# A change to a kernel

A Trainium2 kernel in raw Bass. Each change is traced through the code before it is run; then its result is given, and at the end why.

## The inputs

From the reference program:

~~~python
kernel_name = 'mk_prb_d1_jaxref_r4_c44b06'
~~~

The reference program's inputs, by name, type and shape:

~~~text
L0_attn_x: float32 [2, 2048, 256]
L0_attn_W_Q: float32 [16, 64, 256]
L0_attn_b_Q: float32 [16, 64]
L0_attn_W_K: float32 [16, 64, 256]
L0_attn_b_K: float32 [16, 64]
L0_attn_W_V: float32 [16, 64, 256]
L0_attn_b_V: float32 [16, 64]
L0_attn_W_O: float32 [16, 256, 64]
L0_attn_b_O: float32 [256]
L0_ffn_router_weight: float32 [32, 256]
L0_ffn_e_score_correction_bias: float32 [32]
L0_ffn_gate_up_proj: float32 [32, 256, 256]
L0_ffn_down_proj: float32 [32, 256, 128]
L0_ffn_shared_gate: float32 [512, 256]
L0_ffn_shared_up: float32 [512, 256]
L0_ffn_shared_down: float32 [256, 512]
~~~

## The kernel

This version passes the check below. Parts that the changes do not touch are left out, as marked.

~~~python
from contextlib import ExitStack
import concourse.bass as bass
from concourse import mybir
F32 = mybir.dt.float32
F32R = mybir.dt.float32r
BF16 = mybir.dt.bfloat16
U32 = mybir.dt.uint32
ALU = mybir.AluOpType
ACT = mybir.ActivationFunctionType
AX = mybir.AxisListType
P = 128
B, T, D = 2, 2048, 256
TOK = B * T
NT = TOK // P
DK = D // P
H, DH = 16, 64
E, K = 32, 8
I, SI = 128, 512
CAP = 512
LIMIT, SCALE, EPS = 7.0, 2.5, 1e-5
CH = 512
NC = TOK // CH
TPC = CH // P
NS = T // P
SLOTS = E * CAP
def wait_pos(eng, sem, value):
    if not isinstance(value, int) or value > 0:
        eng.wait_ge(sem, value)
def wait_apart(eng, sem, value, passed):
    if isinstance(value, int):
        wait_pos(eng, sem, value)
    else:
        eng.wait_ge(sem, value)
        eng.sem_inc(passed, 1)
class Memory:
    def __init__(self, nc, stack, tag):
        self.nc, self.stack, self.tag = nc, stack, tag
    def sb(self, name, shape, dt=F32):
        return self.stack.enter_context(self.nc.sbuf_tensor(f"{self.tag}_{name}", shape, dt))
    def ps(self, name, shape, dt=F32):
        return self.stack.enter_context(self.nc.psum_tensor(f"{self.tag}_{name}", shape, dt))
    def sem(self, name):
        return self.stack.enter_context(self.nc.semaphore(f"{self.tag}_{name}"))
    def sems(self, name, n):
        return [self.sem(f"{name}{i}") for i in range(n)]
def project_and_route(nc, io, scr, keep, ahead):
    with ExitStack() as stack:
# ... lines 48 to 61 left out
        bv = m.sb("bv", [P, H * DH])
        bo = m.sb("bo", [P, D])
        eb = m.sb("eb", [P, E])
        stats = m.sb("stats", [P, NT, 6])
        moments = m.sb("moments", [P, NT, 2])
        veps = m.sb("veps", [P, NT])
        minus_half = m.sb("minus_half", [P, NT])
        rstd = m.sb("rstd", [P, NT])
        score = m.sb("score", [P, NT, E])
        mask = m.sb("mask", [P, NT, E])
        weight = m.sb("weight", [P, NT, E])
        key = m.sb("key", [P, NT, E])
        ebase = m.sb("ebase", [P, NT, E])
        tables = m.sb("tables", [P, 2, NT, E])
        ta, tb = tables[:, 0, :, :], tables[:, 1, :, :]
        maskb = m.sb("maskb", [P, NT * E], BF16)
        top = m.sb("top", [P, NT, K])
        wsum = m.sb("wsum", [P, NT])
        earlier = m.sb("earlier", [P, P], BF16)
        onesb = m.sb("onesb", [P, P], BF16)
        stage_i = m.sb("stage_i", [P, 2, K], U32)
        part_hi = m.sb("part_hi", [P, 4, CH], F32R)
        part_lo = m.sb("part_lo", [P, 4, CH], F32R)
        zeros = m.sb("zeros", [P, 1024])[:, :]
        v_rows = part_hi[:, :, :].bitcast(F32)
        silu_g = score[:, :, :].rearrange("p t e -> p (t e)").rearrange("p (u c) -> p u c", c=CH)
        hid = tables[:, :, :, :].rearrange("p a t e -> p (a t e)").rearrange("p (u c) -> p u c", c=CH)
        stage_x = ebase[:, 0:2 * D // E, :].rearrange("p t e -> p (t e)").rearrange("p (q d) -> p q d", d=D)
        qk_sums = ahead["xe"][:, :, 0:CH // D, :].rearrange("p q t d -> p q (t d)")
        score_T = qk_sums[0:E, :, :]
        base = key[:, :, :].rearrange("p t e -> p (t e)").rearrange("p (t d) -> p t d", d=D)
        x_loaded = m.sems("x_loaded", 4)
        wr_loaded = m.sem("wr_loaded")
        weights_loaded = m.sem("weights_loaded")
        zero_made = m.sem("zero_made")
        zero_stored = m.sem("zero_stored")
        consts_made = m.sem("consts_made")
# ... lines 99 to 129 left out
        base_stored = m.sem("base_stored")
        sp_waits, pool_waits = m.sem("sp_waits"), m.sem("pool_waits")
        block = stack.enter_context(nc.Block())
        XG = NT // 4
        ZR = SLOTS // P // 4
        N_WEIGHTS = 11
        ROUTED = 2
        ZEROS_FIRST = 10
        COUNTS_AT = 7
# ... lines 139 to 142 left out
        def _(sp):
            sp.dma_start(wr[:, :, :], io["wr"]).then_inc(wr_loaded, 16)
            for g in range(4):
                sp.dma_start(x_sb[:, g * XG:(g + 1) * XG, :],
                             io["x"][g * XG * P:(g + 1) * XG * P, :].rearrange("(t p) d -> p t d", p=P)
                             ).then_inc(x_loaded[g], 16)
            for dst, src in ((wq, io["wq"]), (wk, io["wk"]), (wv, io["wv"]), (wg, io["wg"]),
                             (wu, io["wu"]), (wd, io["wd"])):
                sp.dma_start(dst[:, :, :], src).then_inc(weights_loaded, 16)
            sp.dma_start(bq[:, :], io["bq"]).then_inc(weights_loaded, 16)
            sp.dma_start(bk[:, :], io["bk"]).then_inc(weights_loaded, 16)
            sp.dma_start(bv[:, :], io["bv"].partition_broadcast(P)).then_inc(weights_loaded, 16)
            sp.dma_start(bo[:, :], io["bo"].partition_broadcast(P)).then_inc(weights_loaded, 16)
            sp.dma_start(eb[:, :], io["eb"].partition_broadcast(P)).then_inc(weights_loaded, 16)
            sp.wait_ge(zero_made, 1)
            def zero_rows(g):
                sp.dma_start(scr["xbuf"].rearrange("(g p r) d -> g p (r d)", p=P, r=4)[g], zeros
                             ).then_inc(zero_stored, 16)
            for g in range(ZEROS_FIRST):
                zero_rows(g)
            sp.dma_start(scr["ye"][SLOTS:SLOTS + P, :], zeros[:, 0:D]).then_inc(zero_stored, 16)
            def store_qk(c):
                for n, u, is_key, pair in qk_units(c):
                    dst = scr["k"].rearrange("(x a) t -> a x t", a=2) if is_key else scr["q"]
                    wait_apart(sp, qk_lo, n + 1, sp_waits)
                    for part, src in ((0, part_hi), (1, part_lo)):
                        sp.dma_start(dst[part, pair * P:(pair + 1) * P, bass.ds(c * CH, CH)],
                                     src[:, u % 4, :].bitcast(F32)).then_inc(qk_stored[u % 4], 16)
                    if isinstance(n, int) and n % 3 == 2:
                        zero_rows(ZEROS_FIRST + n // 3)
            for c in range(ROUTED):
                store_qk(c)
            for g in range(ZEROS_FIRST + ROUTED * H // 3, ZR):
                zero_rows(g)
            with sp.Fori(0, NC) as c:
                wait_apart(sp, base_done, c + 1, sp_waits)
                sp.dma_start(scr["base"][:, bass.ds(c * TPC, TPC), :], base[:, :, :]).then_inc(base_stored, 16)
            with sp.Fori(ROUTED, NC) as c:
                store_qk(c)
            for t in range(NT):
                for half in range(2):
                    n = 2 * t + half
                    wait_apart(sp, v_summed, n + 1, sp_waits)
                    sp.dma_start(scr["v"][half * 8:half * 8 + 8, :, t, :].rearrange("h p c -> p h c"),
                                 v_rows[:, n % 4, :].rearrange("p (h c) -> p h c", c=DH)
                                 ).then_inc(v_stored[n % 4], 16)
            for q in range(2):
                sp.wait_ge(scattered[q], NT // 2 * K * 16)
            for e in range(2):
                load_expert(sp, io, scr, ahead, e, e)
            for n in range(4):
                sp.wait_ge(qk_stored[n], NC * H // 4 * 32)
            for n in range(4):
                sp.wait_ge(v_stored[n], 2 * NT // 4 * 16)
            sp.wait_ge(base_stored, NC * 16)
            sp.wait_ge(zero_stored, (ZR + 1) * 16)
        @block.gpsimd
        def _(pool):
            ident = keep["ident"]
            nc.gpsimd.memset(ident[:, :], 0.0)
            nc.gpsimd.memset(earlier[:, :], 1.0)
            nc.gpsimd.memset(onesb[:, :], 1.0)
            nc.gpsimd.memset(minus_half[:, :], -0.5).then_inc(pool_step, 1)
            pool.wait_ge(pool_step, 1)
            nc.gpsimd.affine_select(out=ident[:, :], in_=ident[:, :], compare_op=ALU.not_equal, fill=1.0,
                                    base=0, pattern=[[-1, P]], channel_multiplier=1)
            nc.gpsimd.affine_select(out=earlier[:, :], in_=earlier[:, :], compare_op=ALU.is_gt, fill=0.0,
                                    base=0, pattern=[[1, P]], channel_multiplier=-1)
            nc.gpsimd.iota(ebase[:, :, :], pattern=[[0, NT], [CAP, E]], base=1, channel_multiplier=0,
                           allow_small_or_imprecise_dtypes=True).then_inc(consts_made, 1)
            for g in range(4):
                tiles = slice(g * XG, (g + 1) * XG)
                wait_apart(pool, moments_done, g + 1, pool_waits)
                nc.gpsimd.tensor_scalar(veps[:, tiles], moments[:, tiles, 1], EPS, None, ALU.add
                                        ).then_inc(pool_step, 1)
                wait_apart(pool, pool_step, g + 2, pool_waits)
                nc.gpsimd.tensor_tensor(rstd[:, tiles], veps[:, tiles], minus_half[:, tiles], ALU.pow
                                        ).then_inc(rstd_done, 1)
            for c in range(ROUTED):
                for n, u, is_key, pair in qk_units(c):
                    pool.wait_ge(qk_sum, n + 1)
                    nc.gpsimd.tensor_tensor(part_lo[:, u % 4, :], qk_sums[:, u % 2, :],
                                            part_hi[:, u % 4, :].bitcast(F32), ALU.subtract).then_inc(qk_lo, 1)
            pool.wait_ge(index_done, 1)
            pool.wait_ge(zero_stored, (ZR + 1) * 16)
            def scatter(i):
                for q in range(2):
                    wait_apart(pool, scattered[q], i * (K * 16), pool_waits)
                    nc.gpsimd.tensor_copy(stage_i[:, q, :], keep["index"][:, bass.ds(2 * i + q, 1), :]
                                          .rearrange("p a k -> p (a k)"))
                    nc.gpsimd.tensor_copy(stage_x[:, q, :], xn[:, bass.ds(2 * i + q, 1), :]
                                          .rearrange("p a d -> p (a d)")).then_inc(staged, 1)
                    wait_apart(pool, staged, 2 * i + q + 1, pool_waits)
                    for k in range(K):
                        nc.gpsimd.indirect_dma_start(
                            out=scr["xbuf"][:, :],
                            out_offset=bass.IndirectOffsetOnAxis(ap=stage_i[:, q, k:k + 1], axis=0),
                            in_=stage_x[:, q, :], in_offset=None,
                            bounds_check=SLOTS - 1, oob_is_err=False).then_inc(scattered[q], 16)
            scatter(0)
            with pool.Fori(1, NT // 2) as i:
                scatter(i)
            for q in range(2):
                pool.wait_ge(scattered[q], NT // 2 * K * 16)
        @block.scalar
        def _(act):
            def sigmoid(c):
                act.wait_ge(logits_done, c + 1)
                wait_pos(act, scores_turned, c - 1)
                nc.scalar.activation(score_T[:, c % 2, :], ps[0:E, 6 + c % 2, :], ACT.Sigmoid
                                     ).then_inc(sigmoid_done, 1)
            for c in range(NC):
                for n in (2 * c, 2 * c + 1):
                    act.wait_ge(xt_ready, n + 1)
                    nc.scalar.copy(xnT[:, n % 2, c * CH:(c + 1) * CH], ps[:, n % 4, :]).then_inc(xnT_done, 1)
                if c:
                    sigmoid(c - 1)
            sigmoid(NC - 1)
            for half in range(2):
                act.wait_ge(scores_turned, (half + 1) * NC // 2)
                nc.scalar.copy(score[:, half * 16:half * 16 + 16, :],
                               ps[:, 4 + half, :].rearrange("p (t e) -> p t e", e=E)).then_inc(score_done, 1)
            def qk_high(c):
                for n, u, is_key, pair in qk_units(c):
                    bias = (bk if is_key else bq)[:, pair:pair + 1]
                    act.wait_ge(qk_ready, n + 1)
                    wait_pos(act, qk_stored[u % 4], (c * 4 + u // 4) * 32)
                    nc.scalar.activation(part_hi[:, u % 4, :], ps[:, 4 + u % 4, :], ACT.Identity, bias=bias
                                         ).then_inc(qk_hi, 1)
                    if isinstance(c, int):
                        wait_pos(act, qk_lo, n - 1)
                        nc.scalar.activation(qk_sums[:, u % 2, :], ps[:, 4 + u % 4, :], ACT.Identity, bias=bias
                                             ).then_inc(qk_sum, 1)
            for c in range(ROUTED):
                qk_high(c)
            with act.Fori(0, NC) as c:
                for u in range(4):
                    act.wait_ge(gu_ready, c * 4 + u + 1)
                    nc.scalar.activation(silu_g[:, u % 2, :], ps[:, 2 * (u % 2), :], ACT.Silu
                                         ).then_inc(silu_done, 1)
            with act.Fori(ROUTED, NC) as c:
                qk_high(c)
        @block.vector
        def _(dve):
# ... lines 287 to 304 left out
            steps = [0]
            def link(ins):
                steps[0] += 1
                ins.then_inc(route_step, 1)
                dve.wait_ge(route_step, steps[0])
            dve.wait_ge(xn_done, NC)
            dve.wait_ge(weights_loaded, N_WEIGHTS * 16)
            link(nc.vector.tensor_tensor(x_sb[:, :, :], x_sb[:, :, :],
                                         bo[:, :].unsqueeze(1).to_broadcast([P, NT, D]), ALU.add))
            dve.wait_ge(score_done, 2)
            link(nc.vector.tensor_tensor(key[:, :, :], score[:, :, :],
                                         eb[:, :].unsqueeze(1).to_broadcast([P, NT, E]), ALU.add))
            for t in range(NT):
                last = nc.vector.max(top[:, t, :], key[:, t, :])
            link(last)
            for t in range(NT):
                last = nc.vector.match_replace(ta[:, t, :], top[:, t, :], key[:, t, :], -3.0e38)
            link(last)
            nc.vector.tensor_tensor(maskb[:, :].rearrange("p (t e) -> p t e", e=E), ta[:, :, :], key[:, :, :],
                                    ALU.not_equal).then_inc(mask_done, 1)
            link(nc.vector.tensor_tensor(mask[:, :, :], ta[:, :, :], key[:, :, :], ALU.not_equal))
            link(nc.vector.tensor_tensor(weight[:, :, :], score[:, :, :], mask[:, :, :], ALU.mult))
            link(nc.vector.tensor_reduce(wsum[:, :], weight[:, :, :], AX.X, ALU.add))
            link(nc.vector.tensor_scalar(wsum[:, :], wsum[:, :], 1e-20, None, ALU.add))
            link(nc.vector.reciprocal(wsum[:, :], wsum[:, :]))
            link(nc.vector.tensor_tensor(weight[:, :, :], weight[:, :, :],
                                         wsum[:, :].unsqueeze(2).to_broadcast([P, NT, E]), ALU.mult))
            nc.vector.tensor_scalar(weight[:, :, :], weight[:, :, :], SCALE, None, ALU.mult)
            dve.wait_ge(counts_done, 1)
            counts = ps[:, 2:4, :].rearrange("p b (t e) -> p (b t) e", e=E)
            within = ps[:, 0:2, :].rearrange("p b (t e) -> p (b t) e", e=E)
            link(nc.vector.tensor_copy(ta[:, :, :], counts))
            a, b = ta, tb
            for s in (1, 2, 4, 8, 16):
                nc.vector.tensor_copy(b[:, 0:s, :], a[:, 0:s, :])
                link(nc.vector.tensor_tensor(b[:, s:NT, :], a[:, s:NT, :], a[:, 0:NT - s, :], ALU.add))
                a, b = b, a
            link(nc.vector.tensor_tensor(b[:, :, :], counts, a[:, :, :], ALU.subtract))
            nc.vector.tensor_tensor(a[:, :, :], within, b[:, :, :], ALU.subtract).then_inc(counts_read, 1)
            dve.wait_ge(counts_read, 1)
            link(nc.vector.scalar_tensor_tensor(out=b[:, :, :], in0=a[:, :, :], scalar=float(CAP),
                                                in1=mask[:, :, :], op0=ALU.is_lt, op1=ALU.mult))
            dve.wait_ge(consts_made, 1)
            link(nc.vector.tensor_tensor(a[:, :, :], a[:, :, :], ebase[:, :, :], ALU.add))
            link(nc.vector.tensor_tensor(key[:, :, :], a[:, :, :], b[:, :, :], ALU.mult))
            for t in range(NT):
                last = nc.vector.max(top[:, t, :], key[:, t, :])
            link(last)
            rows = ta[:, 0:K, :].rearrange("p k e -> p (k e)")
            flat = top[:, :, :].rearrange("p t k -> p (t k)")
            link(nc.vector.tensor_scalar(rows, flat, 0.0, float(SLOTS + 1), ALU.is_equal, ALU.mult))
            nc.vector.scalar_tensor_tensor(out=keep["index"][:, :, :].rearrange("p t k -> p (t k)"), in0=rows,
                                           scalar=-1.0, in1=flat, op0=ALU.add, op1=ALU.add
                                           ).then_inc(index_done, 1)
            dve.wait_ge(index_done, 1)
            for k in range(K):
                link(nc.vector.tensor_tensor(ta[:, :, :], key[:, :, :],
                                             top[:, :, k:k + 1].to_broadcast([P, NT, E]), ALU.is_equal))
                link(nc.vector.tensor_tensor(tb[:, :, :], ta[:, :, :], weight[:, :, :], ALU.mult))
                nc.vector.tensor_reduce(keep["gain"][:, :, k:k + 1], tb[:, :, :], AX.X, ALU.add)
            def shared(c):
                for u in range(4):
                    dve.wait_ge(silu_done, c * 4 + u + 1)
                    if u == 0:
                        wait_pos(dve, down_ready, c)
                    nc.vector.tensor_tensor(hid[:, u, :], silu_g[:, u % 2, :], ps[:, 2 * (u % 2) + 1, :],
                                            ALU.mult).then_inc(hid_done, 1)
                dve.wait_ge(down_ready, c + 1)
                wait_pos(dve, base_stored, c * 16)
                for h in range(2):
                    last = nc.vector.tensor_tensor(base[:, 2 * h:2 * h + 2, :],
                                                   ps[:, 4 + h, :].rearrange("p (t d) -> p t d", d=D),
                                                   x_sb[:, bass.ds(c * TPC + 2 * h, 2), :], ALU.add)
                last.then_inc(base_done, 1)
            shared(0)
# ... lines 380 to 382 left out
            with dve.Fori(ROUTED, NC) as c:
                for n, u, is_key, pair in qk_units(c):
                    bias = (bk if is_key else bq)[:, pair:pair + 1]
                    dve.wait_ge(qk_hi, n + 1)
                    nc.vector.scalar_tensor_tensor(out=part_lo[:, u % 4, :], in0=ps[:, 4 + u % 4, :], scalar=bias,
                                                   in1=part_hi[:, u % 4, :].bitcast(F32), op0=ALU.add,
                                                   op1=ALU.subtract).then_inc(qk_lo, 1)
            for u in range(4):
                dve.wait_ge(qk_stored[u], NC * H // 4 * 32)
            for n in range(2 * NT):
                dve.wait_ge(v_ready, n + 1)
                wait_pos(dve, v_stored[n % 4], (n // 4) * 16)
                nc.vector.tensor_tensor(v_rows[:, n % 4, :], ps[:, n % 4, :],
                                        bv[:, (n % 2) * 512:(n % 2 + 1) * 512], ALU.add).then_inc(v_summed, 1)
        @block.tensor
        def _(pe):
# ... lines 399 to 500 left out
def run_experts(nc, io, scr, keep, ahead, start):
    with ExitStack() as stack:
        m = Memory(nc, stack, "ex")
        ps = m.ps("ps", [P, 8, CH])
        CT = CAP // P
# ... lines 506 to 523 left out
        stored = m.sems("stored", 2)
        sp_waits, pool_waits = m.sem("sp_waits"), m.sem("pool_waits")
        block = stack.enter_context(nc.Block())
        @block.sync
        def _(sp):
            def load(i):
                for q in range(2):
                    e = 2 * i + q
                    wait_apart(sp, turned, 2 * i + q - 1, sp_waits)
                    wait_apart(sp, gu_ready, 2 * i + q - 1, sp_waits)
                    wait_apart(sp, dn_kept, 2 * i + q - 1, sp_waits)
                    load_expert(sp, io, scr, ahead, e, q)
            for part in range(2):
                load_k(sp, scr, start, 0, 0, 0, part)
            load_q(sp, scr, start, 0, 0, 0)
            with sp.Fori(1, E // 2) as i:
                load(i)
        @block.gpsimd
        def _(pool):
            def store(i):
                for q in range(2):
                    e = 2 * i + q
                    wait_apart(pool, ye_done, 2 * i + q + 1, pool_waits)
                    pool.dma_start(scr["ye"][bass.ds(e * CAP, CAP), :].rearrange("(t p) d -> p t d", p=P),
                                   ye[:, q, :, :]).then_inc(stored[q], 16)
            with pool.Fori(0, E // 2) as i:
                store(i)
            for q in range(2):
                pool.wait_ge(stored[q], E // 2 * 16)
        @block.scalar
        def _(act):
            def turn(i, q):
                n = 2 * i + q
                act.wait_ge(turned, n + 1)
                nc.scalar.copy(xeT[:, q, :, :], ps[:, 0:2, :]).then_inc(xeT_done, 1)
            def down(i, q):
                n = 2 * i + q
                act.wait_ge(down_ready, n + 1)
                wait_pos(act, stored[q], i * 16)
                nc.scalar.copy(ye[:, q, :, :].rearrange("p t d -> p (t d)"),
                               ps[:, 2:4, :].rearrange("p b c -> p (b c)")).then_inc(ye_done, 1)
            def silu(i, q):
                n = 2 * i + q
                act.wait_ge(gate_done, n + 1)
                nc.scalar.activation(silu_g[:, q, :], gate[:, q, :], ACT.Silu).then_inc(silu_done, 1)
            for q in range(2):
                turn(0, q)
                silu(0, q)
            def both(i):
                for q in range(2):
                    turn(i, q)
                    down(i - 1, q)
                    silu(i, q)
            both(1)
            with act.Fori(2, E // 2) as i:
                both(i)
            for q in range(2):
                down(E // 2 - 1, q)
        @block.vector
        def _(dve):
            def hidden(i):
                for q in range(2):
                    n = 2 * i + q
                    dve.wait_ge(gu_ready, n + 1)
                    wait_pos(dve, down_ready, n - 1)
                    nc.vector.tensor_copy(dn_old[:, q, :], dn[:, q, :]).then_inc(dn_kept, 1)
                    nc.vector.tensor_scalar(gate[:, q, :], ps[:, 4 + 2 * q, :], LIMIT, None, ALU.min
                                            ).then_inc(gate_done, 1)
                    nc.vector.tensor_scalar(up[:, q, :], ps[:, 5 + 2 * q, :], LIMIT, -LIMIT, ALU.min, ALU.max
                                            ).then_inc(up_done, 1)
                    dve.wait_ge(up_done, n + 1)
                    dve.wait_ge(silu_done, n + 1)
                    nc.vector.tensor_tensor(hid[:, q, :], silu_g[:, q, :], up[:, q, :], ALU.mult
                                            ).then_inc(hid_done, 1)
            hidden(0)
            with dve.Fori(1, E // 2) as i:
                hidden(i)
        @block.tensor
        def _(pe):
            def turn(i, q):
                pe.wait_ge(loaded[q], i * 48 + 48)
                wait_pos(pe, xeT_done, 2 * i + q)
                for k in range(DK):
                    for t in range(CT):
                        last = nc.tensor.transpose(ps[:, k, t * P:(t + 1) * P],
                                                   xe[:, q, t, k * P:(k + 1) * P], keep["ident"][:, :])
                last.then_inc(turned, 1)
            def gate_up(i, q):
                n = 2 * i + q
                pe.wait_ge(xeT_done, n + 1)
                wait_pos(pe, up_done, n - 1)
                for side in range(2):
                    for k in range(DK):
                        last = nc.tensor.matmul(ps[:, 4 + 2 * q + side, :], gu[:, q, k, side * I:(side + 1) * I],
                                                xeT[:, q, k, :], start=(k == 0), stop=(k == DK - 1))
                last.then_inc(gu_ready, 1)
            def down(i, q):
                n = 2 * i + q
                pe.wait_ge(hid_done, n + 1)
                pe.wait_ge(dn_kept, n + 1)
                wait_pos(pe, ye_done, n)
                for t in range(CT):
                    last = nc.tensor.matmul(ps[:, 2 + t // 2, (t % 2) * D:(t % 2 + 1) * D],
                                            hid[:, q, t * P:(t + 1) * P], dn_old[:, q, :], start=True, stop=True)
                last.then_inc(down_ready, 1)
            for q in range(2):
                turn(0, q)
                gate_up(0, q)
            def both(i):
                for q in range(2):
                    turn(i, q)
                    down(i - 1, q)
                    gate_up(i, q)
            both(1)
            with pe.Fori(2, E // 2) as i:
                both(i)
            for q in range(2):
                down(E // 2 - 1, q)
GT = 4
TILES = T // P
GROUPS = TILES // GT
QD = P // 32
MOVED = 13
TURNED = NS - MOVED
PV_LAG = 2 * GT + 1
OUT_LAG = 3 * GT + 2
LAST = OUT_LAG + TILES
PV_PLACES = ((12, 16), (0, 4), (4, 8), (8, 12))
FETCHED = {3: (0, 2), 7: (2, 5), 11: (5, 8)}
SCALED = {6: (0, 2), 10: (2, 5), 14: (5, 8)}
ADDED = {8: (0, 2), 12: (2, 5), 15: (5, 8)}
RING = 4
ACROSS = (0, 2, 1, 3)
EARLY = ((0, 2), (4, 6))
LATE = (2, 4)
PV_BANK, TURN_BANK = 6, 7
def load_q(sp, scr, start, b, h, g):
    for part, dst in ((0, start["q_hh"]), (1, start["q_ll"])):
        src = scr["q"][part, bass.ds(h * DH, DH), b * T + g * CH:b * T + (g + 1) * CH]
        sp.dma_start(dst[:, g % 2, :].bitcast(F32), src.unsqueeze(1).to_broadcast([DH, 2, CH])
                     ).then_inc(start["q_loaded"][g % 2], 16)
def load_k(sp, scr, start, b, h, side, part):
    keys = slice(part * T // 2, (part + 1) * T // 2)
    sp.dma_start(start["k_hl"][:, side, keys].bitcast(F32),
                 scr["k"][bass.ds(h * P, P), b * T + part * T // 2:b * T + (part + 1) * T // 2]
                 ).then_inc(start["k_loaded"][side], 16)
def attend(nc, io, scr, keep, ahead, start):
    with ExitStack() as stack:
        m = Memory(nc, stack, "at")
        ps = m.ps("ps", [P, 8, CH])
        q_hh, q_ll, k_hl, q_loaded, k_loaded = (start[name] for name in ("q_hh", "q_ll", "k_hl",
# ... lines 675 to 678 left out
        prob = m.sb("prob", [P, 2, T])
        blocks = m.sb("blocks", [P, 2, QD, GT, MOVED, 32])
        moved = m.sb("moved", [P, 2, QD, GT, MOVED, 32])
        turned_sb = m.sb("turned_sb", [P, 2, TURNED, QD, GT, 32])
        acc = m.sb("acc", [P, TILES, D])
        half_max = m.sb("half_max", [P, 2, 2])
        neg_max = m.sb("neg_max", [P, 2])
        half_sum = m.sb("half_sum", [P, TILES, 2])
        total = m.sb("total", [P, TILES])
        inv = m.sb("inv", [P, TILES])
        g_index = m.sb("g_index", [P, K], U32)
# ... lines 690 to 698 left out
        max_done = m.sem("max_done")
        early_exp = m.sem("early_exp")
        late_exp = m.sem("late_exp")
        blocks_done = m.sem("blocks_done")
        exchanged = m.sems("exchanged", 2)
        diag_done = m.sem("diag_done")
# ... lines 705 to 708 left out
        sum_step = m.sem("sum_step")
# ... lines 710 to 717 left out
        gathered = m.sems("gathered", 3)
        g_scaled = m.sem("g_scaled")
        g_added = m.sem("g_added")
        sp_waits, pool_waits, act_waits = m.sem("sp_waits"), m.sem("pool_waits"), m.sem("act_waits")
        block = stack.enter_context(nc.Block())
        def slots(b, h):
# ... lines 724 to 745 left out
        def over_heads(eng, body):
            for b in range(B):
                for s in slots(b, 0):
                    body(b, 0, s)
                with nc.Fori(0, H // 2 - 1, engines=[eng.engine], hint_back_edge=True) as i:
                    for u in (1, 2):
                        for s in slots(b, (i, u)):
                            body(b, (i, u), s)
                for s in slots(b, H - 1):
                    body(b, H - 1, s)
        def exchanges(head, g):
            return (head * (GROUPS // 2) + g // 2 + 1) * (QD * (QD - 1) * 16)
        @block.sync
        def _(sp):
            def next_q(b, h, g):
                group = (b * H + h) * GROUPS + g
                wait_apart(sp, late_scored, GT * (group - 1), sp_waits)
                load_q(sp, scr, start, b, h, g)
            def next_k(b, h, side, part):
                wait_apart(sp, late_scored, (b * H + h - 1) * TILES, sp_waits)
                load_k(sp, scr, start, b, h, side, part)
            def load_v(b, h, place):
                wait_apart(sp, pv_done, GT * ((b * H + h) * GROUPS - 1) + place + 1, sp_waits)
                first, end = PV_PLACES[place]
                sp.dma_start(v[:, first:end, :],
                             scr["v"][bass.ds(h, 1), :, b * NS + first:b * NS + end, :]
                             .rearrange("a p t c -> p (a t) c")).then_inc(v_loaded[place], 16)
            def load_wo(b, h, side):
                wait_apart(sp, projected, (b * H + h - 1) * TILES + 1, sp_waits)
                sp.dma_start(wo[:, side, :], io["wo"][bass.ds(h, 1), :, :].rearrange("a p d -> p (a d)")
                             ).then_inc(wo_loaded[side], 16)
            def exchange(b, h, g):
                group = (b * H + h) * GROUPS + g
                wait_apart(sp, pv_done, GT * (group - 1), sp_waits)
                wait_apart(sp, blocks_done, GT * (group + 1), sp_waits)
                for turn in range(1, QD):
                    for r, c in zip(ACROSS, ACROSS[turn:] + ACROSS[:turn]):
                        sp.dma_start(moved[c * 32:(c + 1) * 32, g % 2, r, :, :, :],
                                     blocks[r * 32:(r + 1) * 32, g % 2, c, :, :, :]
                                     ).then_inc(exchanged[g % 2], 16)
            def store_out(b):
                for t in range(TILES):
                    sp.wait_ge(added, ((b + 1) * H - 1) * TILES + t + 1)
                    sp.dma_start(io["out"][(b * TILES + t) * P:(b * TILES + t + 1) * P, :], acc[:, t, :]
                                 ).then_inc(out_stored, 16)
            def head_loads(b, h, side, before, following):
                next_q(b, h, 1)
                if before is not None:
                    exchange(*before, GROUPS - 1)
                next_q(b, h, 2)
                load_v(b, h, 0)
                exchange(b, h, 0)
                load_wo(b, h, side)
                for place in range(1, GT):
                    load_v(b, h, place)
                next_q(b, h, 3)
                if following is not None:
                    next_k(*following, 1 - side, 0)
                exchange(b, h, 1)
                if following is not None:
                    next_q(*following, 0)
                    next_k(*following, 1 - side, 1)
                exchange(b, h, 2)
            for b in range(B):
                head_loads(b, 0, 0, (b - 1, H - 1) if b else None, (b, 1))
                with sp.Fori(0, H // 2 - 1) as i:
                    for u in (1, 2):
                        head_loads(b, 2 * i + u, u % 2, (b, 2 * i + u - 1), (b, 2 * i + u + 1))
                head_loads(b, H - 1, 1, (b, H - 2), (b + 1, 0) if b + 1 < B else None)
            exchange(B - 1, H - 1, GROUPS - 1)
            store_out(B - 1)
            sp.wait_ge(out_stored, TILES * 16)
        def row(k):
            return rows_first[:, k, :] if k < K // 2 else rows_last[:, k - K // 2, :]
        def wait_gathered(eng, n, slot, passed):
            first, end = FETCHED[slot]
            wait_apart(eng, gathered[slot // GT], n * (end - first) * 16 + (end - first) * 16, passed)
        @block.gpsimd
        def _(pool):
            def load_base(b, t):
                pool.dma_start(acc[:, t, :], scr["base"][:, b * TILES + t, :]).then_inc(base_loaded[t % 4], 16)
            def store_first(t):
                pool.dma_start(io["out"][t * P:(t + 1) * P, :], acc[:, t, :]).then_inc(first_stored[t % 4], 16)
            def fetch(b, s):
                h, n = s["h"], s["head"]
                first, end = FETCHED[s["s"]]
                if first == 0:
                    tile = b * TILES + h
                    nc.gpsimd.tensor_copy(g_index[:, :], keep["index"][:, bass.ds(tile, 1), :]
                                          .rearrange("p a k -> p (a k)"))
                    nc.gpsimd.tensor_copy(g_gain[:, :], keep["gain"][:, bass.ds(tile, 1), :]
                                          .rearrange("p a k -> p (a k)")).then_inc(g_staged, 1)
                    wait_apart(pool, g_staged, n + 1, pool_waits)
                for k in range(first, end):
                    nc.gpsimd.indirect_dma_start(
                        out=row(k), out_offset=None, in_=scr["ye"][:, :],
                        in_offset=bass.IndirectOffsetOnAxis(ap=g_index[:, k:k + 1], axis=0),
                        bounds_check=SLOTS, oob_is_err=True).then_inc(gathered[s["s"] // GT], 16)
            def routed(b, s):
                h, n = s["h"], s["head"]
                first, end = ADDED[s["s"]]
                into = acc[:, bass.ds(h, 1), :].rearrange("p a d -> p (a d)")
                for k in range(first, end):
                    wait_apart(pool, g_scaled, n * K + k + 1, pool_waits)
                    nc.gpsimd.tensor_tensor(into, into, row(k), ALU.add).then_inc(g_added, 1)
                    wait_apart(pool, g_added, n * K + k + 1, pool_waits)
            def diagonal(group, parity, half):
                wait_apart(pool, blocks_done, GT * (group + 1), pool_waits)
                wait_apart(pool, pv_done, GT * (group - 1), pool_waits)
                for r in (2 * half, 2 * half + 1):
                    nc.gpsimd.tensor_copy(moved[r * 32:(r + 1) * 32, parity, r, :, :, :],
                                          blocks[r * 32:(r + 1) * 32, parity, r, :, :, :]).then_inc(diag_done, 1)
                wait_apart(pool, diag_done, QD * group + 2 * half + 2, pool_waits)
            def body(b, h, s):
                i = s["s"]
                if i == 0 and isinstance(h, tuple) and h[1] == 1:
                    for q in range(4):
                        pool.wait_ge(base_loaded[q], 64 * (b + 1))
                if s["out"]:
                    group, g, j, behind = s["out"]
                    n, t = group * GT + j, g * GT + j
                    if h == 0 and not behind:
                        pool.wait_ge(base_loaded[t % 4], 64 * b + 16 * (t // 4 + 1))
                    wait_apart(pool, scaled, n + 1, pool_waits)
                    nc.gpsimd.tensor_tensor(acc[:, t, :], acc[:, t, :], scaled_sb[:, t % RING, :], ALU.add
                                            ).then_inc(added, 1)
                    wait_apart(pool, added, n + 1, pool_waits)
                    if b == 0 and h == H - 1 and not behind or b == 1 and h == 0 and behind:
                        store_first(t)
                        if t >= 2:
                            pool.wait_ge(first_stored[(t - 2) % 4], 16 * ((t - 2) // 4 + 1))
                            load_base(1, t - 2)
                if b == 1 and h == 0 and i == OUT_LAG:
                    for t in range(TILES - 2, TILES):
                        pool.wait_ge(first_stored[t % 4], 16 * (t // 4 + 1))
                        load_base(1, t)
                if b == 0 and h == 0 and i < TILES // 2:
                    for t in (2 * i, 2 * i + 1):
                        load_base(0, t)
                if h == 0 and i == K:
                    pool.wait_ge(base_loaded[0], 64 * b + 16)
                if i - 2 in FETCHED:
                    wait_gathered(pool, s["head"], i - 2, pool_waits)
                if s["diag"]:
                    diagonal(*s["diag"])
                if i in FETCHED:
                    fetch(b, s)
                if i in ADDED:
                    routed(b, s)
            over_heads(pool, body)
        @block.tensor
        def _(pe):
            def score(s, half):
                i, head, tile = s["s"], s["head"], s["tile"]
                g, j, side = i // GT, i % GT, s["side"]
                if half == 0:
                    if j == 0:
                        pe.wait_ge(q_loaded[g % 2], 32 * (head * 2 + g // 2) + 32)
                    if i == 0:
                        pe.wait_ge(k_loaded[side], 32 * s["pair"] + 32)
                    wait_pos(pe, early_exp, tile - 1)
                    banks, done = EARLY[i % 2], early_scored
                else:
                    wait_pos(pe, late_exp, tile)
                    banks, done = LATE, late_scored
                for u, bank in enumerate(range(*banks)):
                    c = 2 * half + u
                    for q, first in ((q_hh, True), (q_ll, False)):
                        last = nc.tensor.matmul(ps[:, bank, :], q[:, g % 2, j * P:(j + 1) * P],
                                                k_hl[:, side, c * CH:(c + 1) * CH],
                                                start=first, stop=not first)
                last.then_inc(done, 1)
            def transpose(s):
                tile = s["tile"] - 2
                pe.wait_ge(late_exp, tile + 1)
                wait_pos(pe, copied, tile)
                if s["out"]:
                    wait_pos(pe, scaled, s["out"][0] * GT + s["out"][2])
                for j in range(TURNED):
                    t = MOVED + j
                    last = nc.tensor.transpose(ps[:, TURN_BANK, j * P:(j + 1) * P],
                                               prob[:, s["s"] % 2, t * P:(t + 1) * P], keep["ident"][:, :])
                last.then_inc(turned, 1)
            def times_v(s):
                group, g, place = s["pv"]
                parity = g % 2
                tiles = range(*PV_PLACES[place])
                if place == 0:
                    pe.wait_ge(copied, GT * (group + 1))
                    wait_pos(pe, oT_done, group)
                    pe.wait_ge(diag_done, QD * (group + 1))
                    pe.wait_ge(exchanged[parity], exchanges(s["head"] - (1 if s["s"] < PV_LAG else 0), g))
                pe.wait_ge(v_loaded[place], 16 * (s["head"] + (1 if s["s"] >= PV_LAG else 0)))
                for t in tiles:
                    side = t % 2 * DH
                    p_T = moved[:, parity, :, :, t, :] if t < MOVED else turned_sb[:, parity, t - MOVED, :, :, :]
                    last = nc.tensor.matmul(ps[side:side + DH, PV_BANK, :], v[:, t, :], p_T,
                                            start=(place == 0 and t < tiles[0] + 2),
                                            stop=(place == GT - 1 and t >= tiles[-1] - 1))
                last.then_inc(pv_done, 1)
            def project(s):
                group, g, j, behind = s["out"]
                n = group * GT + j
                if j == 0:
                    pe.wait_ge(oT_done, group + 1)
                    pe.wait_ge(wo_loaded[s["out_side"]], 16 * s["out_pair"] + 16)
                wait_pos(pe, scaled, n)
                if s["late"]:
                    pe.wait_ge(copied, s["tile"] - 1)
                for side in (0, DH):
                    last = nc.tensor.matmul(ps[side:side + DH, TURN_BANK, 0:D],
                                            oT[:, g % 2, j * P + side:j * P + side + DH], wo[:, s["out_side"], :],
                                            start=True, stop=True)
                last.then_inc(projected, 1)
            def body(b, h, s):
                if s["late"]:
                    transpose(s)
# ... lines 963 to 965 left out
                if s["out"]:
                    project(s)
                if s["pv"]:
                    times_v(s)
            over_heads(pe, body)
        @block.scalar
        def _(act):
            def take(s):
                group, parity, j = s["turn"]
                act.wait_ge(turned, s["tile"])
                wait_pos(act, pv_done, GT * (group - 2) + 1)
                nc.scalar.copy(turned_sb[:, parity, :, :, j, :],
                               ps[:, TURN_BANK, 0:TURNED * P].rearrange("p (t r c) -> p t r c", r=QD, c=32)).then_inc(copied, 1)
            def exponent(s, half):
                i, tile = s["s"], s["tile"]
                wait_pos(act, blocks_done, tile - 1)
                if half == 1:
                    act.wait_ge(max_done, tile + 1)
                    wait_pos(act, turned, tile - 1)
                    banks, done = LATE, late_exp
                else:
                    banks, done = EARLY[i % 2], early_exp
                nc.scalar.activation(prob[:, i % 2, half * 1024:(half + 1) * 1024],
                                     ps[:, banks[0]:banks[1], :].rearrange("p b c -> p (b c)"),
                                     ACT.Exp, bias=neg_max[:, i % 2:i % 2 + 1], scale=DH ** -0.5,
                                     accum_out=half_sum[:, i % TILES, half:half + 1]).then_inc(done, 1)
            def scale_out(s):
                group, g, j, _ = s["out"]
                n, t = group * GT + j, g * GT + j
                act.wait_ge(projected, n + 1)
                if j == 0:
                    act.wait_ge(inv_done, group + 1)
                wait_pos(act, added, n + 1 - (RING if s["s"] >= 2 else 2))
                nc.scalar.activation(scaled_sb[:, t % RING, :], ps[:, TURN_BANK, 0:D], ACT.Identity,
                                     scale=inv[:, t:t + 1]).then_inc(scaled, 1)
            def body(b, h, s):
                if s["out"]:
                    scale_out(s)
                if s["scores"]:
                    exponent(s, 1)
                if s["turn"]:
                    take(s)
                if s["scores"]:
                    exponent(s, 0)
                if s["pv"] and s["pv"][2] == GT - 1:
                    group, g, _ = s["pv"]
                    act.wait_ge(pv_done, GT * (group + 1))
                    wait_pos(act, projected, GT * (group - 1) + 1)
                    nc.scalar.copy(oT[:, g % 2, :].rearrange("p (j r c) -> p r j c", r=QD, c=32),
                                   ps[:, PV_BANK, :].rearrange("p (r j c) -> p r j c", j=GT, c=32)
                                   ).then_inc(oT_done, 1)
                if s["s"] in SCALED:
                    first, end = SCALED[s["s"]]
                    wait_gathered(act, s["head"], s["s"] - 3, act_waits)
                    for k in range(first, end):
                        nc.scalar.activation(row(k), row(k), ACT.Identity, scale=g_gain[:, k:k + 1]
                                             ).then_inc(g_scaled, 1)
            over_heads(act, body)
        @block.vector
        def _(dve):
            def maximum(s, half):
                i, tile = s["s"], s["tile"]
                dve.wait_ge(late_scored if half else early_scored, tile + 1)
                banks = LATE if half else EARLY[i % 2]
                nc.vector.tensor_reduce(half_max[:, i % 2, half:half + 1], ps[:, banks[0]:banks[1], :],
                                        AX.XY, ALU.max).then_inc(max_step, 1)
                if half == 1:
                    dve.wait_ge(max_step, 2 * tile + 2)
                    wait_pos(dve, early_exp, tile - 1)
                    nc.vector.tensor_scalar(neg_max[:, i % 2:i % 2 + 1], half_max[:, i % 2, 0:1],
                                            half_max[:, i % 2, 1:2], -(DH ** -0.5), ALU.max, ALU.mult
                                            ).then_inc(max_done, 1)
            def turn_blocks(s):
                group, parity, j = s["turn"]
                g = (s["s"] - 1) // GT % GROUPS
                back = 1 if s["s"] == 0 else 0
                dve.wait_ge(early_exp, s["tile"])
                if j == 0:
                    wait_pos(dve, exchanged[parity], exchanges(s["head"] - back, g) - QD * (QD - 1) * 16)
                    wait_pos(dve, diag_done, QD * (group - 1))
                nc.vector.transpose(blocks[:, parity, :, j, :, :].rearrange("p c t k -> p t c k"),
                                    prob[:, (s["s"] - 1) % 2, 0:MOVED * P].rearrange("p (t c k) -> p t c k", c=QD, k=32)
                                    ).then_inc(blocks_done, 1)
            def body(b, h, s):
                if s["scores"]:
                    maximum(s, 0)
                    maximum(s, 1)
                if s["turn"]:
                    turn_blocks(s)
                if s["pv"] and s["pv"][2] == 0:
                    group, g, _ = s["pv"]
                    tiles = slice(g * GT, (g + 1) * GT)
                    dve.wait_ge(early_exp, GT * (group + 1))
                    nc.vector.tensor_tensor(total[:, tiles], half_sum[:, tiles, 0], half_sum[:, tiles, 1], ALU.add
                                            ).then_inc(sum_step, 1)
                    dve.wait_ge(sum_step, group + 1)
                    nc.vector.reciprocal(inv[:, tiles], total[:, tiles]).then_inc(inv_done, 1)
            over_heads(dve, body)
def build(nc, io):
    scr = {
        "xbuf": nc.dram_tensor("xbuf", (SLOTS, D), F32, kind="Internal").ap(),
        "ye": nc.dram_tensor("ye", (SLOTS + P, D), F32, kind="Internal").ap(),
        "q": nc.dram_tensor("q_parts", (2, H * DH, TOK), F32, kind="Internal").ap(),
        "k": nc.dram_tensor("k_parts", (H * P, TOK), F32, kind="Internal").ap(),
        "v": nc.dram_tensor("v_rows", (H, P, NT, DH), F32, kind="Internal").ap(),
        "base": nc.dram_tensor("base", (P, NT, D), F32, kind="Internal").ap(),
    }
    with ExitStack() as stack:
        m = Memory(nc, stack, "keep")
        keep = {
            "ident": m.sb("ident", [P, P]),
            "index": m.sb("index", [P, NT, K], U32),
            "gain": m.sb("gain", [P, NT, K]),
# ... lines 1079 to 1097 left out
def kernel(**inputs):
# ... lines 1099 to 1102 left out
    def halves(w):
        return w.T.reshape(DK, P, -1).transpose(1, 0, 2)
# ... lines 1105 to 1126 left out
    for name, v in laid.items():
        v = np.ascontiguousarray(v)
        arrays[f"in_{name}"] = v
        io[name] = nc.dram_tensor(f"in_{name}", v.shape, mybir.dt.from_np(v.dtype), kind="ExternalInput").ap()
    io["out"] = nc.dram_tensor("out", (TOK, D), F32, kind="ExternalOutput").ap()
# ... lines 1132 to 1135 left out
~~~

## The check

Each version is built for the chip and then run in the instruction-level simulator with its race detector on. The run must end, and the outputs must be finite and agree with the reference within bounds. A version can fail by a data race, a semaphore race, a deadlock, NaN or inf, wrong values, a read of memory that it has not written, or a refusal by the build. The simulator fills memory that was never written with NaN and refuses most reads of bytes that still belong to an earlier tile.

## Change 1, to the kernel above

~~~diff
--- before.py
+++ after.py
@@ -77,6 +77,7 @@
         maskb = m.sb("maskb", [P, NT * E], BF16)
         top = m.sb("top", [P, NT, K])
         wsum = m.sb("wsum", [P, NT])
+        spare = m.sb("spare", [P, 1])
         earlier = m.sb("earlier", [P, P], BF16)
         onesb = m.sb("onesb", [P, P], BF16)
         stage_i = m.sb("stage_i", [P, 2, K], U32)
@@ -208,6 +209,8 @@
                                     base=0, pattern=[[-1, P]], channel_multiplier=1)
             nc.gpsimd.affine_select(out=earlier[:, :], in_=earlier[:, :], compare_op=ALU.is_gt, fill=0.0,
                                     base=0, pattern=[[1, P]], channel_multiplier=-1)
+            nc.gpsimd.iota(spare[:, :], pattern=[[0, 1]], base=SLOTS + 1, channel_multiplier=1,
+                           allow_small_or_imprecise_dtypes=True)
             nc.gpsimd.iota(ebase[:, :, :], pattern=[[0, NT], [CAP, E]], base=1, channel_multiplier=0,
                            allow_small_or_imprecise_dtypes=True).then_inc(consts_made, 1)
             for g in range(4):
@@ -352,7 +355,7 @@
             link(last)
             rows = ta[:, 0:K, :].rearrange("p k e -> p (k e)")
             flat = top[:, :, :].rearrange("p t k -> p (t k)")
-            link(nc.vector.tensor_scalar(rows, flat, 0.0, float(SLOTS + 1), ALU.is_equal, ALU.mult))
+            link(nc.vector.tensor_scalar(rows, flat, 0.0, spare[:, :], ALU.is_equal, ALU.mult))
             nc.vector.scalar_tensor_tensor(out=keep["index"][:, :, :].rearrange("p t k -> p (t k)"), in0=rows,
                                            scalar=-1.0, in1=flat, op0=ALU.add, op1=ALU.add
                                            ).then_inc(index_done, 1)
@@ -649,10 +652,11 @@
 OUT_LAG = 3 * GT + 2
 LAST = OUT_LAG + TILES
 PV_PLACES = ((12, 16), (0, 4), (4, 8), (8, 12))
-FETCHED = {3: (0, 2), 7: (2, 5), 11: (5, 8)}
-SCALED = {6: (0, 2), 10: (2, 5), 14: (5, 8)}
-ADDED = {8: (0, 2), 12: (2, 5), 15: (5, 8)}
+FETCHED = {2: (0, 2), 6: (2, 5), 10: (5, 8)}
+SCALED = {5: (0, 2), 9: (2, 5), 13: (5, 8)}
+ADDED = {7: (0, 2), 11: (2, 5), 15: (5, 8)}
 RING = 4
+FIRST_TILES = (14, 15, 13, 12)
 ACROSS = (0, 2, 1, 3)
 EARLY = ((0, 2), (4, 6))
 LATE = (2, 4)
@@ -840,7 +844,7 @@
                     nc.gpsimd.indirect_dma_start(
                         out=row(k), out_offset=None, in_=scr["ye"][:, :],
                         in_offset=bass.IndirectOffsetOnAxis(ap=g_index[:, k:k + 1], axis=0),
-                        bounds_check=SLOTS, oob_is_err=True).then_inc(gathered[s["s"] // GT], 16)
+                        bounds_check=SLOTS + P - 1, oob_is_err=True).then_inc(gathered[s["s"] // GT], 16)
             def routed(b, s):
                 h, n = s["h"], s["head"]
                 first, end = ADDED[s["s"]]
@@ -882,16 +886,23 @@
                 if b == 0 and h == 0 and i < TILES // 2:
                     for t in (2 * i, 2 * i + 1):
                         load_base(0, t)
-                if h == 0 and i == K:
+                if h == 0 and i in ADDED:
                     pool.wait_ge(base_loaded[0], 64 * b + 16)
-                if i - 2 in FETCHED:
-                    wait_gathered(pool, s["head"], i - 2, pool_waits)
+                if i - 3 in FETCHED:
+                    wait_gathered(pool, s["head"], i - 3, pool_waits)
                 if s["diag"]:
                     diagonal(*s["diag"])
                 if i in FETCHED:
                     fetch(b, s)
                 if i in ADDED:
                     routed(b, s)
+                if s["pv"] and s["pv"][2] == 2:
+                    group, g, _ = s["pv"]
+                    tiles = slice(g * GT, (g + 1) * GT)
+                    wait_apart(pool, early_exp, GT * (group + 1), pool_waits)
+                    nc.gpsimd.tensor_tensor(total[:, tiles], half_sum[:, tiles, 0], half_sum[:, tiles, 1], ALU.add
+                                            ).then_inc(sum_step, 1)
+                    wait_apart(pool, sum_step, group + 1, pool_waits)
             over_heads(pool, body)
         @block.tensor
         def _(pe):
@@ -931,17 +942,19 @@
                 parity = g % 2
                 tiles = range(*PV_PLACES[place])
                 if place == 0:
+                    tiles = FIRST_TILES
                     pe.wait_ge(copied, GT * (group + 1))
                     wait_pos(pe, oT_done, group)
-                    pe.wait_ge(diag_done, QD * (group + 1))
-                    pe.wait_ge(exchanged[parity], exchanges(s["head"] - (1 if s["s"] < PV_LAG else 0), g))
                 pe.wait_ge(v_loaded[place], 16 * (s["head"] + (1 if s["s"] >= PV_LAG else 0)))
-                for t in tiles:
+                for n, t in enumerate(tiles):
+                    if place == 0 and n == 2:
+                        pe.wait_ge(diag_done, QD * (group + 1))
+                        pe.wait_ge(exchanged[parity], exchanges(s["head"] - (1 if s["s"] < PV_LAG else 0), g))
                     side = t % 2 * DH
                     p_T = moved[:, parity, :, :, t, :] if t < MOVED else turned_sb[:, parity, t - MOVED, :, :, :]
                     last = nc.tensor.matmul(ps[side:side + DH, PV_BANK, :], v[:, t, :], p_T,
-                                            start=(place == 0 and t < tiles[0] + 2),
-                                            stop=(place == GT - 1 and t >= tiles[-1] - 1))
+                                            start=(place == 0 and n < 2),
+                                            stop=(place == GT - 1 and n >= len(tiles) - 2))
                 last.then_inc(pv_done, 1)
             def project(s):
                 group, g, j, behind = s["out"]
@@ -1052,12 +1065,9 @@
                     maximum(s, 1)
                 if s["turn"]:
                     turn_blocks(s)
-                if s["pv"] and s["pv"][2] == 0:
+                if s["pv"] and s["pv"][2] == 3:
                     group, g, _ = s["pv"]
                     tiles = slice(g * GT, (g + 1) * GT)
-                    dve.wait_ge(early_exp, GT * (group + 1))
-                    nc.vector.tensor_tensor(total[:, tiles], half_sum[:, tiles, 0], half_sum[:, tiles, 1], ALU.add
-                                            ).then_inc(sum_step, 1)
                     dve.wait_ge(sum_step, group + 1)
                     nc.vector.reciprocal(inv[:, tiles], total[:, tiles]).then_inc(inv_done, 1)
             over_heads(dve, body)
~~~

### Trace

1. The diff, hunk by hunk.
   - `spare` [P, 1] F32 is new in `project_and_route`.
   - A Pool `iota` fills `spare`, before the `ebase` iota.
   - The vector `tensor_scalar` into `rows` takes `spare[:, :]` in place of `float(SLOTS + 1)`.
   - `FETCHED`, `SCALED` and `ADDED` keys move to 2/6/10, 5/9/13, 7/11/15. `FIRST_TILES` is new.
   - The gather's `bounds_check` becomes `SLOTS + P - 1`.
   - Pool waits: `h == 0 and i in ADDED` on `base_loaded[0]`, and `i - 3 in FETCHED` on `gathered`.
   - The sum into `total` moves from vector (place 0) to Pool (place 2), with `early_exp` and `sum_step`.
   - `times_v` takes tiles 14, 15, 13, 12 at place 0 and waits for `diag_done` and `exchanged` before the third.
   - The vector reciprocal moves to place 3 and loses its `early_exp` wait.

2. `spare`: who writes it before vector reads it? The iota gives 16385 + p. It stands before the `ebase` iota, which carries `.then_inc(consts_made, 1)`. Vector runs `dve.wait_ge(consts_made, 1)` before the changed line. The Trainium skill's GPSIMD page says an instruction completes only when all eight cores are done, and each core takes its share in order, so the second iota's completion covers the first. Closed.

3. Is the operand legal? `spare` is one fp32 value per partition in SBUF; the Trainium skill's VectorE page allows such a pointer beside an immediate. `rows` is [P, K·E = 256] and `flat` is [P, NT·K = 256]. The growth is 4 bytes a partition before padding.

4. Indices. For `flat` = 0, `rows` = 16385 + p and the index is 16385 + p - 1 + 0 = 16384 + p, at most 16511. For `flat` = f > 0 it is f - 1. All are exact in fp32. The scatter has bounds `SLOTS - 1` = 16383 with `oob_is_err=False`, so spare rows are dropped as 16384 was. The gather limit is 16384 + 127 = 16511, and `ye` has 16512 rows. Rows 16384 to 16511 are zeroed by `scr["ye"][SLOTS:SLOTS + P, :]`, whose completion counts in `zero_stored`. The gather reads written zeros.

5. Gather slots. `s["s"] // GT` for 2, 6, 10 gives 0, 1, 2, as 3, 7, 11 did. Scalar waits with `s["s"] - 3`: 5→2, 9→6, 13→10. Pool waits with `i - 3` at 5, 9, 13. For head 0 the values are 32, 48, 48; for head 1 they are 64, 96, 96. Counts agree.

6. Can a gather overwrite a row, `g_index` or `g_gain` still in use? Rows 0 and 1 are refilled at slot 2 of the next head; their adds ran at slot 7, closed by `wait_apart(pool, g_added, ...)`. Rows 2 to 4 are added at 11 and refilled at 6; rows 5 to 7 at 15 and 10. The last gather reading `g_index` is waited for at slot 13. The last scalar read of `g_gain`, slot 13, is behind `g_scaled` at Pool's slot 15. The rows' allocation is left out, so any alias there is not judged.

7. `acc` for head 0. At b=0, Pool issues tile 0 at slot 0, tile 4 at slot 2, tile 8 at slot 4 and tile 12 at slot 6, all on `base_loaded[0]`. The wait for 16 now stands at slot 7 instead of 8. Is a different set in flight? No load on that semaphore falls between: slot 7 issues tiles 14 and 15, semaphores 2 and 3. The set is unchanged at the earlier slot. At b=1, with output lag 14, slot 0 handles t=2 and loads tile 0, slot 4 loads tile 4, and slot 8 loads tile 8. At slot 7 the wait for 80 has only two loads behind it, one fewer than at slot 8. The repeated waits at 11 and 15 are already met.

8. `total` on Pool. By the constants, place 2 of groups 0 to 3 falls at slots 11, 15, 3, 7 (the last two in the next head); the exact records in `slots` are left out. Pool waits `early_exp` for 4·(group + 1): 4, 8, ..., 512. Scalar does `exponent(s, 1)` before `exponent(s, 0)`, and only the latter raises `early_exp`; scalar is FIFO, so both columns of `half_sum` are written. Operands are SBUF fp32, legal for Pool.

9. May scalar overwrite `half_sum` before Pool reads it? Pool's sum raises `sum_step`; vector waits it at place 3, then `inv_done`; scalar waits `inv_done` in `scale_out` with j=0. Group 0: sum 11, reciprocal 12, scale 14, overwrite at next slot 0. Group 1: 15, 0, 2, overwrite 4. Group 2: 3, 4, 6, overwrite 8. Group 3: 7, 8, 10, overwrite 12. Each scale precedes the overwrite in scalar's order. Ordered.

10. `total` and `inv` reuse. Pool's next write of a group's `total` comes a head later, after its wait on `scaled`, which follows scalar's wait on `inv_done`, so vector's read is finished. Vector's next write of `inv` waits `sum_step`, which follows Pool's `early_exp` wait for the new head, which follows scalar's old `scale_out` reads. The removed vector wait therefore leaves a path through Pool.

11. Does the new Pool-to-vector edge form a cycle? Vector at slot 12 needs Pool through slot 11. Pool there needs `scaled` of slot 11, `g_scaled` from scalar's slot 9, and earlier exponentials. Scalar's slot 11 needs vector's slot 11 maxima at most. Vector at slot 0 needs Pool's slot 15, which needs scalar's 13 and 15. Vector's maximum and transpose of a slot precede its reciprocal wait. `diagonal` needs `blocks_done` of a completed group and an older `pv_done`; its slot is left out, but those producers do not sit behind a reciprocal of a later slot as far as printed lines show. No cycle found.

12. `times_v`, place 0. Tiles 14 and 15 use `turned_sb` indices 1 and 2, ready by `pe.wait_ge(copied, GT * (group + 1))`; `PV_PLACES[0]` = (12, 16) loads their `v`. `wait_pos(pe, oT_done, group)` still precedes the first write of bank 6, so scalar's read of that bank is over. Tile 12 alone reads `moved`, and it is fourth, after the wait at `n == 2`. Tile 13 is index 0 of `turned_sb`.

13. Accumulation flags. Sides: 14→0, 15→64, 13→64, 12→0. `start` for n < 2 opens partitions 0–63 and 64–127 once each. The Trainium skill's PSUM page says the clearing goes by bank and quadrant, so the two halves do not clear each other. `stop` at place 3 falls on tiles 10 and 11. Sixteen tiles are each added once; scalar's reuse wait `GT * (group - 2) + 1` still covers all `turned_sb` reads, since these stay in place 0.

14. Weighing. No fault is found on the printed lines. The riskiest new access is Pool's read of `half_sum` against scalar's rewrite a head later; it closes through `act.wait_ge(inv_done, group + 1)`. The remaining doubt is in the unseen slot records and row buffers. The forecast is a pass.

Verdict before the run: it passes the check (chance of passing: 86 in 100).

### Result

The version passed the check. It also gave the right result on a Trainium2 chip.

## Why change 1 passed

A near version failed with a data race:

~~~text
RaceCondition: Serialization hazard (Pool instruction with Q7 core 2 reading SBUF partitions 32-47 then Pool instruction with Q7 core 0 reading SBUF partitions 32-47): the earlier instruction is Pool instruction #445 and engine Pool is only synchronized with Pool instructions through #444 when the current instruction issues; two Q7 cores both reading, or both writing, the same 16 SBUF partitions at the same time can corrupt data and hang the Pool engine (seen on trn2 hardware). Make the Pool engine wait for the earlier instruction's completion before it issues the current one.
Earlier instruction:
[cut]
~~~

From that version to this one:

~~~diff
--- before.py
+++ after.py
@@ -903,4 +903,5 @@
                     nc.gpsimd.tensor_tensor(total[:, tiles], half_sum[:, tiles, 0], half_sum[:, tiles, 1], ALU.add
                                             ).then_inc(sum_step, 1)
+                    wait_apart(pool, sum_step, group + 1, pool_waits)
             over_heads(pool, body)
         @block.tensor
~~~

The riskiest spot is the sum moved onto Pool. `nc.gpsimd.tensor_tensor(total[:, tiles], half_sum[:, tiles, 0], ...)` starts at partition 0, so Q7 core 2 reads partitions 32-47. Pool also runs `diagonal`, whose copies read `blocks[r * 32:(r + 1) * 32, ...]`. With r = 1 the operand starts at partition 32, and core 0 reads partitions 32-47.

The message states the rule: two cores must not both read, or both write, the same 16 partitions at once. It speaks of partitions and not of buffers, and here the two buffers, `half_sum` and `blocks`, are unrelated. The Trainium skill's GPSIMD page adds that consecutive Pool instructions are no barrier between cores.

The line that keeps this right is `wait_apart(pool, sum_step, group + 1, pool_waits)` after the sum. The near version lacks only it. Its message has core 2 reading 32-47 in Pool instruction #445, with Pool synchronized only through #444, then core 0 reading the same partitions. The printed part of the message names neither instruction, but the code settles both. The earlier one is the sum, whose completion is all that the added line waits for. The later one is the r = 1 copy, the only printed Pool compute instruction whose operands start at partition 32. The waits in `diagonal` on `blocks_done` and `pv_done` do not complete the sum. Inside `diagonal` the 32-row copies cover disjoint partitions, and it ends with its own wait on `diag_done`.

The version also gave the right result on a chip. The near version on a chip: not run.

The trace in hindsight. The forecast was right, but the trace did not reach the point on which the near version failed. Steps 8 to 11 order the sum against scalar and vector; no step asks which Pool instruction follows it or which Q7 cores then share partitions. The wait on `sum_step` that ends the added Pool block appears only in step 1's list, never as the line that separates two Pool instructions. Step 14 names another risk, the reuse of `half_sum`, which does close.

Step 8's slots and step 11's position for `diagonal` rest on the left-out `slots`, and step 6 leaves the row buffers' place open. The passing runs show that no cycle or harmful alias appeared there.

To carry over. When a compute instruction moves onto Pool beside others with a different start partition, map each one's Q7 cores to partitions and check that Pool waits for its completion before the next, even if they share no buffer.
